# A change to a kernel

A Trainium2 kernel in raw Bass. Each change is traced through the code before it is run; then its result is given, and at the end why.

## The inputs

The reference program's inputs, by name, type and shape:

~~~text
r_dense_features: float32 [2048, 128]
ids: int32 [2048, 26]
tbl_0: float32 [1250, 128]
tbl_1: float32 [1250, 128]
tbl_2: float32 [12500, 128]
tbl_3: float32 [12500, 128]
tbl_4: float32 [12500, 128]
tbl_5: float32 [12500, 128]
tbl_6: float32 [1250, 128]
tbl_7: float32 [1250, 128]
tbl_8: float32 [1000, 128]
tbl_9: float32 [1000, 128]
tbl_10: float32 [1000, 128]
tbl_11: float32 [125000, 128]
tbl_12: float32 [1250, 128]
tbl_13: float32 [1000, 128]
tbl_14: float32 [1250, 128]
tbl_15: float32 [1250, 128]
tbl_16: float32 [12500, 128]
tbl_17: float32 [12500, 128]
tbl_18: float32 [1250, 128]
tbl_19: float32 [1000, 128]
tbl_20: float32 [12500, 128]
tbl_21: float32 [1000, 128]
tbl_22: float32 [12500, 128]
tbl_23: float32 [1250, 128]
tbl_24: float32 [1250, 128]
tbl_25: float32 [1250, 128]
W_top1: float32 [607, 512]
b_top1: float32 [512]
W_top2: float32 [512, 256]
b_top2: float32 [256]
W_top3: float32 [256, 1]
~~~

## The kernel

This version passes the check below.

~~~python
import numpy as np
import concourse.bass as bass
from concourse import mybir
from contextlib import ExitStack
F32 = mybir.dt.float32
F32R = mybir.dt.float32r
I32 = mybir.dt.int32
ACT = mybir.ActivationFunctionType
ALU = mybir.AluOpType
BATCH, DIM, TABLES = 2048, 128, 26
FEATURES = TABLES + 1
HID1, HID2 = 512, 256
PAIRS = FEATURES * (FEATURES - 1) // 2
P = 128
TILE, CHUNK_TILES = P, 2
TILES = BATCH // TILE
CHUNK = TILE * CHUNK_TILES
CHUNKS = BATCH // CHUNK
MEMBERS = 4
GROUPS = TILE // MEMBERS
CHUNK_GROUPS = GROUPS * CHUNK_TILES
GROUP_COLS = MEMBERS * FEATURES
BATCH_GROUPS = 4
GRAM_BATCHES = GROUPS // BATCH_GROUPS
TURNS = [([8, 9], 8), ([10, 13], 8), ([19, 21], 8), ([0, 1], 10)]
PICKED = [f for of_turn, _ in TURNS for f in of_turn]
PARTS_OF = {f: parts for of_turn, parts in TURNS for f in of_turn}
GATHERED = [f for f in range(TABLES) if f not in PICKED]
NT = len(TURNS)
PICK_ITEMS = [(turn, part) for turn, (_, parts) in enumerate(TURNS) for part in range(parts)]
PICKS = len(PICK_ITEMS)
PICK_END = [sum(parts for _, parts in TURNS[:turn + 1]) for turn in range(NT)]
PART_KINDS = sorted(set(PARTS_OF.values()))
PART_AT = {f: sum(PARTS_OF[g] for g in PICKED[:n]) for n, f in enumerate(PICKED)}
ALL_PARTS = sum(PARTS_OF[f] for f in PICKED)
RING = 4
ID_SLOTS = 6
UNIT_SIZES = [4, 4, 4, 3, 3]
NU = len(UNIT_SIZES)
UNIT_END = [sum(UNIT_SIZES[:u + 1]) for u in range(NU)]
UNITS = [GATHERED[UNIT_END[u] - UNIT_SIZES[u]:UNIT_END[u]] for u in range(NU)]
ROW_SLOTS = 5
PLACE = {f: 1 + n for n, f in enumerate(GATHERED + PICKED)}
EMB_SLOTS = 3
SHIFTS = (FEATURES - 1) // 2
PAIR_TILES = 3
PAIR_F = FEATURES // PAIR_TILES
PAIR_ROWS = SHIFTS * PAIR_F
WRAP_F = FEATURES - SHIFTS
H1_TILES, H2_TILES = HID1 // P, HID2 // P
ACCS = H1_TILES + H2_TILES + 1
LAST_K = [PAIR_TILES] * H1_TILES + [H1_TILES - 1] * H2_TILES + [H2_TILES - 1]
MLP_ITEMS = [(acc, k) for acc in range(ACCS) for k in range(LAST_K[acc] + 1)]
SPANS = [(c * CHUNK, CHUNK) for c in range(CHUNKS - 1)] + [((TILES - 2 + j) * TILE, TILE) for j in range(2)]
LAST_Q = len(SPANS) - 2
SCRATCH_DMAS = 2 * MEMBERS
ODD_PICKS, SECOND_PICKS = 5, 20
L1_ITEMS = [(acc, k) for acc, k in MLP_ITEMS if acc < H1_TILES]
L2_ITEMS = [(acc, k) for acc, k in MLP_ITEMS if H1_TILES <= acc < ACCS - 1]
L3_ITEMS = [(acc, k) for acc, k in MLP_ITEMS if acc == ACCS - 1]
def merge(*lists):
    keyed = [((n + 0.5) / len(x), i, v) for i, x in enumerate(lists) for n, v in enumerate(x)]
    return [v for _, _, v in sorted(keyed, key=lambda k: k[:2])]
def turn_tables(turn):
    n0 = PICKED.index(TURNS[turn][0][0])
    return range(n0, n0 + len(TURNS[turn][0]))
def columns(event):
    kind, which = event[0], event[1:]
    if kind == "pairs":
        return 0
    if kind == "gram":
        return 4 * BATCH_GROUPS * GROUP_COLS
    if kind == "pick":
        return 2 * len(TURNS[PICK_ITEMS[which[1]][0]][0]) * CHUNK
    q, (acc, k) = which
    return (3 if acc < H1_TILES and k > 0 else 4) * SPANS[q][1]
def layers(q):
    return [[("mlp", q, m) for m in of_layer] for of_layer in (L1_ITEMS, L2_ITEMS, L3_ITEMS)]
def filler(t):
    gram = [("gram", t - 1, b) for b in range(GRAM_BATCHES)]
    if t % 2 == 0:
        first = ODD_PICKS if t > 2 else SECOND_PICKS
        picks = [("pick", t // 2, n) for n in range(first, PICKS)]
        return picks[:2] + gram + picks[2:]
    c = (t + 1) // 2
    first = ODD_PICKS if t > 1 else SECOND_PICKS
    picks = [("pick", c, n) for n in range(first)] if c < CHUNKS else []
    if t == 1:
        return picks[:2] + gram + picks[2:]
    q = (t - 3) // 2
    one, two, three = layers(q)
    split = [("pairs", q, k) for k in range(PAIR_TILES)]
    return picks[:1] + split + gram + one + picks[1:3] + two + picks[3:] + three
def schedule():
    out = [("table", n) for n in turn_tables(0)]
    for u in range(NU):
        out.append(("unit", 0, u))
        if u < NT:
            picks = [("pick", 0, n) for n in range(PICK_END[u - 1] if u else 0, PICK_END[u])]
            tables = [("table", n) for n in turn_tables(u + 1)] if u + 1 < NT else []
            out += picks[:2] + tables + picks[2:]
    out.append(("weights",))
    for t in range(1, TILES):
        items = filler(t)
        total = sum(columns(x) for x in items)
        done, u = 0, 0
        for x in items:
            out.append(x)
            done += columns(x)
            while u < NU - 1 and done * UNIT_END[-1] >= total * UNIT_END[u]:
                out.append(("unit", t, u))
                u += 1
        out += [("unit", t, v) for v in range(u, NU)]
    out += [("gram", TILES - 1, b) for b in range(GRAM_BATCHES)] + [("write",)]
    for q in range(LAST_Q, LAST_Q + 2):
        out += [("pairs", q, k) for k in range(PAIR_TILES)] + sum(layers(q), [])
    return out
def one_hots_at(event):
    if event[0] != "pick":
        return []
    i = PICKS * event[1] + event[2] + RING
    return [i] if i < PICKS * CHUNKS else []
def build(nc, gathered_ids, picked_ids, x_t, x_p, tables, w_pairs, w_dense_a, w_dense_b, b1, w2, b2, w3, eye, row_of, out):
    ids_t = gathered_ids.rearrange("(t p) f -> p t f", p=P)
    picked_ids_c = picked_ids.rearrange("n (c m) -> c n m", m=CHUNK)
    events = schedule()
    scratch = nc.dram_tensor("gram_scratch", [2, FEATURES + SHIFTS, FEATURES, MEMBERS, CHUNK_GROUPS], F32).ap()
    last_scratch = nc.dram_tensor("last_scratch", [2, FEATURES + SHIFTS, FEATURES, MEMBERS, GROUPS], F32).ap()
    with ExitStack() as ctx:
        def sb(name, shape, dt=F32):
            return ctx.enter_context(nc.sbuf_tensor(name, shape, dt))
        def pb(name):
            return ctx.enter_context(nc.psum_tensor(name, [P, 512], F32))
        def sem(name):
            return ctx.enter_context(nc.semaphore(name))
        index = sb("index", [P, TILES, len(GATHERED)], I32)
        rows = sb("rows", [P, ROW_SLOTS, 4, DIM])
        x_tile = sb("x_tile", [P, 2, TILE])
        emb = sb("emb", [P, EMB_SLOTS, GROUPS, FEATURES, MEMBERS])
        halves = sb("halves", [P, 2, ALL_PARTS * DIM], F32R)
        row_sb = sb("row_sb", [P, len(PART_KINDS), max(PART_KINDS)])
        ids_sb = sb("ids_sb", [P, ID_SLOTS, 2 * CHUNK], I32)
        one_hot = sb("one_hot", [P, RING, 2 * CHUNK], F32R)
        gram = sb("gram", [P, MEMBERS, FEATURES, CHUNK_GROUPS])
        raw_pairs = sb("raw_pairs", [PAIR_ROWS, PAIR_TILES, CHUNK])
        pairs = sb("pairs", [PAIR_ROWS, 2, PAIR_TILES, CHUNK], F32R)
        wp = sb("wp", [PAIR_ROWS, 2, PAIR_TILES, HID1], F32R)
        x_mlp = sb("x_mlp", [P, CHUNK])
        wx_sb = sb("wx_sb", [P, HID1])
        w2_sb = sb("w2_sb", [P, H1_TILES, HID2])
        w3_sb = sb("w3_sb", [P, H2_TILES])
        b1_sb = sb("b1_sb", [P, H1_TILES])
        b2_sb = sb("b2_sb", [P, H2_TILES])
        eye_sb = sb("eye_sb", [P, P])
        hidden = sb("hidden", [P, H1_TILES + H2_TILES, CHUNK])
        h1, h2 = hidden[:, 0:H1_TILES], hidden[:, H1_TILES:]
        y_row = h1[0:1, 0, :]
        gram_flat = gram[:].rearrange("r s g q -> r (s g q)")
        tile_cols = MEMBERS * FEATURES * GROUPS
        last_gram = [gram_flat[:, j * tile_cols:(j + 1) * tile_cols].rearrange(
            "r (s g q) -> r s g q", s=MEMBERS, g=FEATURES) for j in range(2)]
        spare = emb[:, EMB_SLOTS - 1].rearrange("d q f s -> d (q f s)")
        raw_tables = []
        for f in PICKED:
            home, first = (spare, TURNS[NT - 1][0][0]) if f in TURNS[NT - 1][0] else (gram_flat, PICKED[0])
            at = (PART_AT[f] - PART_AT[first]) * DIM
            raw_tables.append(home[:, at:at + PARTS_OF[f] * DIM])
        raw_wp = hidden[0:PAIR_ROWS].rearrange("r m n -> r (m n)").rearrange("r (k n) -> r k n", k=PAIR_TILES)
        wxb_at = PART_AT[TURNS[NT - 1][0][0]] * DIM
        wxb_sb = gram_flat[:, wxb_at:wxb_at + HID1]
        unit_ps = [pb(f"unit_ps{i}") for i in range(2)]
        gram_ps = [pb(f"gram_ps{i}") for i in range(2)]
        mlp_ps = [pb(f"mlp_ps{i}") for i in range(2)]
        turn_ps = [pb(f"turn_ps{i}") for i in range(2)]
        index_in = [sem(f"index_in{i}") for i in range(2)]
        ids_in = [sem(f"ids_in{i}") for i in range(ID_SLOTS)]
        table_in = [sem(f"table_in{n}") for n in range(len(PICKED))]
        high_split, low_split = sem("high_split"), sem("low_split")
        row_in, eye_in, wp_in, weights_in = sem("row_in"), sem("eye_in"), sem("wp_in"), sem("weights_in")
        wp_high, wp_split, dense_summed = sem("wp_high"), sem("wp_split"), sem("dense_summed")
        x_in, x_placed = [sem(f"x_in{i}") for i in range(2)], sem("x_placed")
        gathered = [sem(f"gathered{i}") for i in range(ROW_SLOTS)]
        unit_ready, unit_taken = sem("unit_ready"), sem("unit_taken")
        one_hot_ready, one_hot_used, turn_taken = sem("one_hot_ready"), sem("one_hot_used"), sem("turn_taken")
        gram_ready, gram_taken = sem("gram_ready"), sem("gram_taken")
        scratch_out, last_out = sem("scratch_out"), sem("last_out")
        x_mlp_in, pairs_in = sem("x_mlp_in"), [sem(f"pairs_in{k}") for k in range(PAIR_TILES)]
        pairs_high, pairs_split = sem("pairs_high"), sem("pairs_split")
        mlp_ready, mlp_taken, y_out = sem("mlp_ready"), sem("mlp_taken"), sem("y_out")
        WEIGHT_DMAS = 6
        def table_half(half, n):
            at = PART_AT[PICKED[n]] * DIM
            return halves[:, half, at:at + PARTS_OF[PICKED[n]] * DIM]
        def emb_place(t, place, n):
            return emb[:, t % EMB_SLOTS, :, place:place + n, :].rearrange("d q f s -> d f q s")
        def landed(n):
            return 16 * sum(UNIT_SIZES[m % NU] for m in range(n % ROW_SLOTS, n + 1, ROW_SLOTS))
        def write_members(engine, own, to, members, written):
            for s in members:
                engine.dma_start(to[0:FEATURES, :, s], own[s:GROUP_COLS:MEMBERS, s]).then_inc(written, 16)
                engine.dma_start(to[FEATURES:, WRAP_F:, s],
                                 own[s:MEMBERS * SHIFTS:MEMBERS, s, WRAP_F:]).then_inc(written, 16)
        block = ctx.enter_context(nc.Block())
        @block.sync
        def _(sp):
            def load_ids(c, turn):
                n = NT * c + turn
                if n >= ID_SLOTS:
                    before, of = divmod(n - ID_SLOTS, NT)
                    sp.wait_ge(one_hot_ready, PICKS * before + PICK_END[of])
                n0, n1 = turn_tables(turn)[0], turn_tables(turn)[-1] + 1
                sp.dma_start(ids_sb[:, n % ID_SLOTS, :].rearrange("p (a m) -> p a m", m=CHUNK),
                             picked_ids_c[c][n0:n1].unsqueeze(0).broadcast_to([P, n1 - n0, CHUNK])
                             ).then_inc(ids_in[n % ID_SLOTS], 16)
            def load_table(n):
                f = PICKED[n]
                sp.dma_start(raw_tables[n], tables[f].rearrange("(p r) d -> p (r d)", r=PARTS_OF[f])
                             ).then_inc(table_in[n], 16)
            def load_x(t):
                if t >= 2:
                    sp.wait_ge(x_placed, t - 1)
                sp.dma_start(x_tile[:, t % 2, :], x_t[:, t * TILE:(t + 1) * TILE]).then_inc(x_in[t % 2], 16)
            def read_pairs(of, groups, col):
                n = MEMBERS * groups
                row = FEATURES * n
                for k in range(PAIR_TILES):
                    first = of[1 + PAIR_F * k, PAIR_F * k, 0, :]
                    src = bass.AP(tensor=first.tensor, offset=first.offset,
                                  ap=[[row, SHIFTS], [row + n, PAIR_F], [1, n]])
                    sp.dma_start(raw_pairs[:, k, col:col + n], src
                                 ).then_inc(pairs_in[k], 16)
            def bounce(c):
                sp.wait_ge(gram_taken, GRAM_BATCHES * CHUNK_TILES * (c + 1))
                write_members(sp, gram, scratch[c % 2], range(MEMBERS), scratch_out)
                if c:
                    sp.wait_ge(mlp_ready, ACCS * (c - 1) + H1_TILES)
                sp.dma_start(x_mlp[:, :], x_p[:, c * CHUNK:(c + 1) * CHUNK]).then_inc(x_mlp_in, 16)
                sp.wait_ge(scratch_out, 16 * SCRATCH_DMAS * (c + 1))
                read_pairs(scratch[c % 2], CHUNK_GROUPS, 0)
            def bounce_tile(j):
                sp.wait_ge(gram_taken, GRAM_BATCHES * (TILES - 1 + j))
                write_members(sp, last_gram[j], last_scratch[j], range(2) if j else range(MEMBERS),
                              last_out if j else scratch_out)
                if j == 0:
                    sp.wait_ge(mlp_ready, ACCS * (LAST_Q - 1) + H1_TILES)
                    sp.dma_start(x_mlp[:, :], x_p[:, (CHUNKS - 1) * CHUNK:]).then_inc(x_mlp_in, 16)
                if j == 0:
                    sp.wait_ge(scratch_out, 16 * SCRATCH_DMAS * CHUNKS)
                else:
                    sp.wait_ge(last_out, 16 * SCRATCH_DMAS)
                    for k in range(PAIR_TILES):
                        sp.wait_ge(pairs_in[k], 16 * CHUNKS)
                read_pairs(last_scratch[j], GROUPS, j * TILE)
            def store(q):
                at, n = SPANS[q]
                sp.wait_ge(mlp_taken, ACCS * (q + 1))
                sp.dma_start(out[0:1, at:at + n], y_row[:, 0:n]).then_inc(y_out, 16)
            sp.dma_start(index[:, 0, :], ids_t[:, 0, :]).then_inc(index_in[0], 16)
            for turn in range(NT):
                for n in turn_tables(turn):
                    load_table(n)
                load_ids(0, turn)
                if turn == 0:
                    sp.dma_start(index[:, 1:, :], ids_t[:, 1:, :]).then_inc(index_in[1], 16)
            for t in range(2):
                load_x(t)
            sp.dma_start(raw_wp, w_pairs).then_inc(wp_in, 16)
            for n in range(NT, ID_SLOTS):
                load_ids(*divmod(n, NT))
            for dst, src in ((wx_sb[:], w_dense_a), (wxb_sb, w_dense_b), (w2_sb[:], w2), (w3_sb[:], w3),
                             (b1_sb[:], b1), (b2_sb[:], b2)):
                sp.dma_start(dst, src).then_inc(weights_in, 16)
            for t in range(1, TILES):
                if t + 1 < TILES:
                    load_x(t + 1)
                if t % 2:
                    if t < TILES - 1:
                        load_ids((t + 1) // 2, NT - 2)
                        load_ids((t + 1) // 2, NT - 1)
                    if t == TILES - 1:
                        bounce_tile(0)
                        store(LAST_Q - 1)
                else:
                    bounce(t // 2 - 1)
                    if t >= 4:
                        store(t // 2 - 2)
                    if t // 2 + 1 < CHUNKS:
                        load_ids(t // 2 + 1, 0)
                        load_ids(t // 2 + 1, 1)
            bounce_tile(1)
            store(LAST_Q)
            store(LAST_Q + 1)
            sp.wait_ge(y_out, 16 * len(SPANS))
        @block.gpsimd
        def _(pool):
            for t in range(TILES):
                if t < 2:
                    pool.wait_ge(index_in[t], 16)
                for u, unit in enumerate(UNITS):
                    n = NU * t + u
                    if n >= ROW_SLOTS:
                        pool.wait_ge(unit_ready, n - ROW_SLOTS + 1)
                    for a, f in enumerate(unit):
                        nc.gpsimd.indirect_dma_start(
                            out=rows[:, n % ROW_SLOTS, a, :], out_offset=None, in_=tables[f],
                            in_offset=bass.IndirectOffsetOnAxis(ap=index[:, t, PLACE[f] - 1:PLACE[f]], axis=0),
                        ).then_inc(gathered[n % ROW_SLOTS], 16)
        @block.tensor
        def _(pe):
            def unit(t, u):
                n = NU * t + u
                pe.wait_ge(gathered[n % ROW_SLOTS], landed(n))
                if n >= 2:
                    pe.wait_ge(unit_taken, n - 1)
                for a in range(UNIT_SIZES[u]):
                    last = nc.tensor.transpose(unit_ps[n % 2][:, a * TILE:(a + 1) * TILE],
                                               rows[:, n % ROW_SLOTS, a, :], eye_sb[:, :])
                last.then_inc(unit_ready, 1)
            def gram_batch(t, b):
                if b == 0:
                    pe.wait_ge(unit_taken, NU * (t + 1))
                    pe.wait_ge(x_placed, t + 1)
                    pe.wait_ge(turn_taken, NT * (t // CHUNK_TILES + 1))
                n = GRAM_BATCHES * t + b
                if n >= 2:
                    pe.wait_ge(gram_taken, n - 1)
                for a in range(BATCH_GROUPS):
                    q = b * BATCH_GROUPS + a
                    group = emb[:, t % EMB_SLOTS, q].rearrange("d f s -> d (f s)")
                    last = nc.tensor.matmul(gram_ps[n % 2][0:GROUP_COLS, a * GROUP_COLS:(a + 1) * GROUP_COLS],
                                            group, group, start=True, stop=True)
                last.then_inc(gram_ready, 1)
            def pick(c, n):
                turn, part = PICK_ITEMS[n]
                of_turn, parts = TURNS[turn]
                if part == 0:
                    if c == 0:
                        pe.wait_ge(low_split, turn_tables(turn)[-1] + 1)
                    if NT * c + turn >= 2:
                        pe.wait_ge(turn_taken, NT * c + turn - 1)
                pe.wait_ge(one_hot_ready, PICKS * c + n + 1)
                for a, f in enumerate(of_turn):
                    at = (PART_AT[f] + part) * DIM
                    for half in range(2):
                        last = nc.tensor.matmul(
                            turn_ps[(NT * c + turn) % 2][:, a * CHUNK:(a + 1) * CHUNK], halves[:, half, at:at + DIM],
                            one_hot[:, (PICKS * c + n) % RING, a * CHUNK:(a + 1) * CHUNK],
                            start=(part == 0 and a == 0 and half == 0),
                            stop=(part == parts - 1 and a == len(of_turn) - 1 and half == 1),
                            skip_group_check=True)
                last.then_inc(one_hot_used, 1)
            def products(q, acc, k):
                at, n = SPANS[q]
                col = TILE if q == LAST_Q + 1 else 0
                if acc < H1_TILES:
                    m = slice(acc * P, (acc + 1) * P)
                    if k == 0:
                        return [(wx_sb[:, m], x_mlp[:, col:col + n])]
                    high, low = pairs[:, 0, k - 1, col:col + n], pairs[:, 1, k - 1, col:col + n]
                    return [(wp[:, 0, k - 1, m], high), (wp[:, 0, k - 1, m], low), (wp[:, 1, k - 1, m], high)]
                if acc < H1_TILES + H2_TILES:
                    m = acc - H1_TILES
                    return [(w2_sb[:, k, m * P:(m + 1) * P], h1[:, k, 0:n])]
                return [(w3_sb[:, k:k + 1], h2[:, k, 0:n])]
            def mlp_item(q, acc, k):
                done = ACCS * q
                if acc == 0 and k == 0:
                    pe.wait_ge(x_mlp_in, 16 * (min(q, LAST_Q) + 1))
                    if q == 0:
                        pe.wait_ge(weights_in, 16 * WEIGHT_DMAS)
                        pe.wait_ge(dense_summed, 1)
                        pe.wait_ge(wp_split, 1)
                if acc == 0 and k > 0:
                    pe.wait_ge(pairs_split, PAIR_TILES * q + k)
                if k == 0 and done + acc >= 2:
                    pe.wait_ge(mlp_taken, done + (acc if acc in (H1_TILES, ACCS - 1) else acc - 1))
                n = SPANS[q][1]
                o = mlp_ps[(done + acc) % 2][0:(1 if acc == ACCS - 1 else P), 0:n]
                pieces = products(q, acc, k)
                for i, (lhs, rhs) in enumerate(pieces):
                    last = nc.tensor.matmul(o, lhs, rhs, start=(k == 0 and i == 0),
                                            stop=(k == LAST_K[acc] and i == len(pieces) - 1))
                if k == LAST_K[acc]:
                    last.then_inc(mlp_ready, 1)
            pe.wait_ge(eye_in, 16)
            for kind, *which in events:
                if kind == "unit":
                    unit(*which)
                elif kind == "gram":
                    gram_batch(*which)
                elif kind == "pick":
                    pick(*which)
                elif kind == "mlp":
                    mlp_item(which[0], *which[1])
        @block.scalar
        def _(act):
            def take_unit(t, u):
                n, size = NU * t + u, UNIT_SIZES[u]
                if u == 0:
                    if t == EMB_SLOTS - 1:
                        act.wait_ge(low_split, len(PICKED))
                    if t >= EMB_SLOTS:
                        act.wait_ge(gram_ready, GRAM_BATCHES * (t - EMB_SLOTS + 1))
                act.wait_ge(unit_ready, n + 1)
                nc.scalar.copy(emb_place(t, PLACE[UNITS[u][0]], size),
                               unit_ps[n % 2][:, 0:size * TILE].rearrange("d (f q s) -> d f q s", f=size, s=MEMBERS)
                               ).then_inc(unit_taken, 1)
                if u == NU - 1:
                    act.wait_ge(x_in[t % 2], 16 * (t // 2 + 1))
                    nc.scalar.copy(emb_place(t, 0, 1)[:, 0],
                                   x_tile[:, t % 2, :].rearrange("d (q s) -> d q s", s=MEMBERS)).then_inc(x_placed, 1)
            def take_batch(t, b):
                n = GRAM_BATCHES * t + b
                act.wait_ge(gram_ready, n + 1)
                last = t >= TILES - CHUNK_TILES
                if b == 0 and t % CHUNK_TILES == 0 and t:
                    act.wait_ge(scratch_out, 16 * SCRATCH_DMAS * (t // CHUNK_TILES))
                if n == 0:
                    act.wait_ge(low_split, turn_tables(NT - 1)[0])
                    act.wait_ge(dense_summed, 1)
                to = last_gram[t % CHUNK_TILES] if last else gram
                q0 = b * BATCH_GROUPS + (0 if last else t % CHUNK_TILES * GROUPS)
                nc.scalar.copy(to[0:GROUP_COLS, :, :, q0:q0 + BATCH_GROUPS],
                               gram_ps[n % 2][0:GROUP_COLS, 0:BATCH_GROUPS * GROUP_COLS].rearrange(
                                   "r (q g s) -> r s g q", q=BATCH_GROUPS, s=MEMBERS)).then_inc(gram_taken, 1)
            def take_turn(c, turn):
                size, place = len(TURNS[turn][0]), PLACE[TURNS[turn][0][0]]
                act.wait_ge(one_hot_used, PICKS * c + PICK_END[turn])
                if c == 1 and turn == 0:
                    act.wait_ge(low_split, len(PICKED))
                if c and turn == 0:
                    act.wait_ge(gram_ready, GRAM_BATCHES * (CHUNK_TILES * c + 2 - EMB_SLOTS))
                src = turn_ps[(NT * c + turn) % 2][:, 0:size * CHUNK].rearrange(
                    "d (f j q s) -> d f j q s", f=size, j=CHUNK_TILES, s=MEMBERS)
                for j in range(CHUNK_TILES):
                    last = nc.scalar.copy(emb_place(CHUNK_TILES * c + j, place, size), src[:, :, j])
                last.then_inc(turn_taken, 1)
            def take_acc(q, acc):
                act.wait_ge(mlp_ready, ACCS * q + acc + 1)
                n = SPANS[q][1]
                src = mlp_ps[(ACCS * q + acc) % 2]
                if acc == 0 and q:
                    act.wait_ge(y_out, 16 * q)
                if acc == 0 and q == 0:
                    act.wait_ge(wp_split, 1)
                if acc < H1_TILES:
                    nc.scalar.activation(h1[:, acc, 0:n], src[:, 0:n], ACT.Relu,
                                         bias=b1_sb[:, acc:acc + 1]).then_inc(mlp_taken, 1)
                elif acc < ACCS - 1:
                    m = acc - H1_TILES
                    nc.scalar.activation(h2[:, m, 0:n], src[:, 0:n], ACT.Relu,
                                         bias=b2_sb[:, m:m + 1]).then_inc(mlp_taken, 1)
                else:
                    nc.scalar.copy(y_row[:, 0:n], src[0:1, 0:n]).then_inc(mlp_taken, 1)
            act.dma_start(row_sb[:], row_of).then_inc(row_in, 16)
            act.dma_start(eye_sb[:, :], eye).then_inc(eye_in, 16)
            def cast_table(n):
                act.wait_ge(table_in[n], 16)
                nc.scalar.copy(table_half(0, n), raw_tables[n]).then_inc(high_split, 1)
            for kind, *which in events:
                if kind == "table":
                    cast_table(*which)
                elif kind == "unit":
                    take_unit(*which)
                elif kind == "gram":
                    take_batch(*which)
                elif kind == "pick" and which[1] + 1 in PICK_END:
                    take_turn(which[0], PICK_END.index(which[1] + 1))
                elif kind == "mlp" and which[1][1] == LAST_K[which[1][0]]:
                    take_acc(which[0], which[1][0])
                elif kind == "write":
                    act.wait_ge(gram_taken, GRAM_BATCHES * TILES)
                    write_members(act, last_gram[1], last_scratch[1], range(2, MEMBERS), last_out)
        @block.vector
        def _(dve):
            def build_one_hot(i):
                c, n = divmod(i, PICKS)
                turn, part = PICK_ITEMS[n]
                of_turn, parts = TURNS[turn]
                slot = (NT * c + turn) % ID_SLOTS
                if part == 0:
                    dve.wait_ge(ids_in[slot], 16 * ((NT * c + turn) // ID_SLOTS + 1))
                if i >= RING:
                    dve.wait_ge(one_hot_used, i + 1 - RING)
                size = len(of_turn) * CHUNK
                kind = PART_KINDS.index(parts)
                nc.vector.tensor_scalar(one_hot[:, i % RING, 0:size], ids_sb[:, slot, 0:size],
                                        row_sb[:, kind, part:part + 1], None, ALU.is_equal).then_inc(one_hot_ready, 1)
            def split_table(n):
                dve.wait_ge(high_split, n + 1)
                nc.vector.tensor_tensor(table_half(1, n), raw_tables[n],
                                        table_half(0, n).bitcast(F32), ALU.subtract).then_inc(low_split, 1)
            def split_weights():
                dve.wait_ge(weights_in, 16 * WEIGHT_DMAS)
                nc.vector.tensor_tensor(wx_sb[:, :], wx_sb[:, :], wxb_sb, ALU.add).then_inc(dense_summed, 1)
                dve.wait_ge(wp_in, 16)
                nc.vector.tensor_copy(wp[:, 0], raw_wp).then_inc(wp_high, 1)
                dve.wait_ge(wp_high, 1)
                nc.vector.tensor_tensor(wp[:, 1], raw_wp, wp[:, 0].bitcast(F32),
                                        ALU.subtract).then_inc(wp_split, 1)
            def split_pairs(q, k):
                n = SPANS[q][1]
                col = TILE if q == LAST_Q + 1 else 0
                whole, high = raw_pairs[:, k, col:col + n], pairs[:, 0, k, col:col + n]
                dve.wait_ge(pairs_in[k], 16 * (q + 1))
                nc.vector.tensor_copy(high, whole).then_inc(pairs_high, 1)
                dve.wait_ge(pairs_high, PAIR_TILES * q + k + 1)
                nc.vector.tensor_tensor(pairs[:, 1, k, col:col + n], whole, high.bitcast(F32),
                                        ALU.subtract).then_inc(pairs_split, 1)
            dve.wait_ge(row_in, 16)
            for i in range(RING):
                build_one_hot(i)
            for event in events:
                for i in one_hots_at(event):
                    build_one_hot(i)
                if event[0] == "table":
                    split_table(event[1])
                elif event[0] == "weights":
                    split_weights()
                elif event[0] == "pairs":
                    split_pairs(*event[1:])
def pair_rows():
    feature_at = [0] + [1 + f for f in GATHERED + PICKED]
    index = {}
    for i in range(FEATURES):
        for j in range(i + 1, FEATURES):
            index[i, j] = len(index)
    found = np.zeros((PAIR_ROWS, PAIR_TILES), np.int64)
    for k in range(PAIR_TILES):
        for d in range(SHIFTS):
            for n in range(PAIR_F):
                f = PAIR_F * k + n
                a, b = feature_at[f], feature_at[(f + d + 1) % FEATURES]
                found[d * PAIR_F + n, k] = index[min(a, b), max(a, b)]
    return found
def sample_order():
    order = []
    for at, n in SPANS:
        order += [at + MEMBERS * q + s for s in range(MEMBERS) for q in range(n // MEMBERS)]
    return np.array(order)
def kernel(**inputs):
    import concourse.bacc as bacc
    from concourse.bass_utils import run_bass_kernel_spmd
    a = {k: np.ascontiguousarray(v) for k, v in inputs.items()}
    w1 = a["W_top1"]
    order = sample_order()
    row_of = np.zeros((P, len(PART_KINDS), max(PART_KINDS)), np.float32)
    for kind, parts in enumerate(PART_KINDS):
        row_of[:, kind, :parts] = np.arange(P * parts).reshape(P, parts)
    arrays = {
        "gathered_ids": np.ascontiguousarray(a["ids"][:, GATHERED]),
        "picked_ids": np.ascontiguousarray(a["ids"][:, PICKED].T),
        "x_t": np.ascontiguousarray(a["r_dense_features"].T),
        "x_p": np.ascontiguousarray(a["r_dense_features"][order].T),
        "w_pairs": np.ascontiguousarray(w1[DIM:DIM + PAIRS][pair_rows()]),
        "w_dense_a": np.ascontiguousarray(w1[:DIM]),
        "w_dense_b": np.ascontiguousarray(w1[DIM + PAIRS:]),
        "b1": np.ascontiguousarray(a["b_top1"].reshape(H1_TILES, P).T),
        "w2": np.ascontiguousarray(a["W_top2"].reshape(H1_TILES, P, HID2).transpose(1, 0, 2)),
        "b2": np.ascontiguousarray(a["b_top2"].reshape(H2_TILES, P).T),
        "w3": np.ascontiguousarray(a["W_top3"].reshape(H2_TILES, P).T),
        "eye": np.eye(P, dtype=np.float32),
        "row_of": row_of,
    }
    for f in range(TABLES):
        table = a[f"tbl_{f}"]
        if f in PICKED:
            blank = np.zeros((P * PARTS_OF[f] - table.shape[0], DIM), np.float32)
            table = np.concatenate([table, blank])
        arrays[f"tbl_{f}"] = table
    nc = bacc.Bacc("TRN2", target_bir_lowering=False, num_devices=1)
    ap = {k: nc.dram_tensor(k, v.shape, mybir.dt.from_np(v.dtype), kind="ExternalInput").ap()
          for k, v in arrays.items()}
    out = nc.dram_tensor("y", (1, BATCH), F32, kind="ExternalOutput").ap()
    build(nc, ap["gathered_ids"], ap["picked_ids"], ap["x_t"], ap["x_p"], [ap[f"tbl_{f}"] for f in range(TABLES)],
          ap["w_pairs"], ap["w_dense_a"], ap["w_dense_b"], ap["b1"], ap["w2"], ap["b2"], ap["w3"], ap["eye"],
          ap["row_of"], out)
    r = run_bass_kernel_spmd(nc, [arrays], core_ids=[0])
    y = np.asarray(r.results[0]["y"]).reshape(BATCH)
    return y[np.argsort(order)].reshape(BATCH, 1)
~~~

## The check

Each version is built for the chip and then run in the instruction-level simulator with its race detector on. The run must end, and the outputs must be finite and agree with the reference within bounds. A version can fail by a data race, a semaphore race, a deadlock, NaN or inf, wrong values, a read of memory that it has not written, or a refusal by the build. The simulator fills memory that was never written with NaN and refuses most reads of bytes that still belong to an earlier tile.

## Change 1, to the kernel above

~~~diff
--- before.py
+++ after.py
@@ -54,7 +54,7 @@
 SPANS = [(c * CHUNK, CHUNK) for c in range(CHUNKS - 1)] + [((TILES - 2 + j) * TILE, TILE) for j in range(2)]
 LAST_Q = len(SPANS) - 2
 SCRATCH_DMAS = 2 * MEMBERS
-ODD_PICKS, SECOND_PICKS = 5, 20
+ODD_PICKS, SECOND_PICKS = 12, 20
 L1_ITEMS = [(acc, k) for acc, k in MLP_ITEMS if acc < H1_TILES]
 L2_ITEMS = [(acc, k) for acc, k in MLP_ITEMS if H1_TILES <= acc < ACCS - 1]
 L3_ITEMS = [(acc, k) for acc, k in MLP_ITEMS if acc == ACCS - 1]
@@ -138,7 +138,7 @@
         x_tile = sb("x_tile", [P, 2, TILE])
         emb = sb("emb", [P, EMB_SLOTS, GROUPS, FEATURES, MEMBERS])
         halves = sb("halves", [P, 2, ALL_PARTS * DIM], F32R)
-        row_sb = sb("row_sb", [P, len(PART_KINDS), max(PART_KINDS)])
+        row_sb = sb("row_sb", [P, len(PART_KINDS) * max(PART_KINDS)])
         ids_sb = sb("ids_sb", [P, ID_SLOTS, 2 * CHUNK], I32)
         one_hot = sb("one_hot", [P, RING, 2 * CHUNK], F32R)
         gram = sb("gram", [P, MEMBERS, FEATURES, CHUNK_GROUPS])
@@ -168,7 +168,8 @@
         raw_wp = hidden[0:PAIR_ROWS].rearrange("r m n -> r (m n)").rearrange("r (k n) -> r k n", k=PAIR_TILES)
         wxb_at = PART_AT[TURNS[NT - 1][0][0]] * DIM
         wxb_sb = gram_flat[:, wxb_at:wxb_at + HID1]
-        unit_ps = [pb(f"unit_ps{i}") for i in range(2)]
+        unit_ps = pb("unit_ps")
+        row_ps = pb("row_ps")[:, 0:len(PART_KINDS) * max(PART_KINDS)]
         gram_ps = [pb(f"gram_ps{i}") for i in range(2)]
         mlp_ps = [pb(f"mlp_ps{i}") for i in range(2)]
         turn_ps = [pb(f"turn_ps{i}") for i in range(2)]
@@ -176,7 +177,7 @@
         ids_in = [sem(f"ids_in{i}") for i in range(ID_SLOTS)]
         table_in = [sem(f"table_in{n}") for n in range(len(PICKED))]
         high_split, low_split = sem("high_split"), sem("low_split")
-        row_in, eye_in, wp_in, weights_in = sem("row_in"), sem("eye_in"), sem("wp_in"), sem("weights_in")
+        row_in, row_placed, eye_in, wp_in, weights_in = sem("row_in"), sem("row_placed"), sem("eye_in"), sem("wp_in"), sem("weights_in")
         wp_high, wp_split, dense_summed = sem("wp_high"), sem("wp_split"), sem("dense_summed")
         x_in, x_placed = [sem(f"x_in{i}") for i in range(2)], sem("x_placed")
         gathered = [sem(f"gathered{i}") for i in range(ROW_SLOTS)]
@@ -281,12 +282,12 @@
                         bounce_tile(0)
                         store(LAST_Q - 1)
                 else:
+                    if t // 2 + 1 < CHUNKS:
+                        load_ids(t // 2 + 1, 0)
+                        load_ids(t // 2 + 1, 1)
                     bounce(t // 2 - 1)
                     if t >= 4:
                         store(t // 2 - 2)
-                    if t // 2 + 1 < CHUNKS:
-                        load_ids(t // 2 + 1, 0)
-                        load_ids(t // 2 + 1, 1)
             bounce_tile(1)
             store(LAST_Q)
             store(LAST_Q + 1)
@@ -310,10 +311,10 @@
             def unit(t, u):
                 n = NU * t + u
                 pe.wait_ge(gathered[n % ROW_SLOTS], landed(n))
-                if n >= 2:
-                    pe.wait_ge(unit_taken, n - 1)
+                if n >= 1:
+                    pe.wait_ge(unit_taken, n)
                 for a in range(UNIT_SIZES[u]):
-                    last = nc.tensor.transpose(unit_ps[n % 2][:, a * TILE:(a + 1) * TILE],
+                    last = nc.tensor.transpose(unit_ps[:, a * TILE:(a + 1) * TILE],
                                                rows[:, n % ROW_SLOTS, a, :], eye_sb[:, :])
                 last.then_inc(unit_ready, 1)
             def gram_batch(t, b):
@@ -403,7 +404,7 @@
                         act.wait_ge(gram_ready, GRAM_BATCHES * (t - EMB_SLOTS + 1))
                 act.wait_ge(unit_ready, n + 1)
                 nc.scalar.copy(emb_place(t, PLACE[UNITS[u][0]], size),
-                               unit_ps[n % 2][:, 0:size * TILE].rearrange("d (f q s) -> d f q s", f=size, s=MEMBERS)
+                               unit_ps[:, 0:size * TILE].rearrange("d (f q s) -> d f q s", f=size, s=MEMBERS)
                                ).then_inc(unit_taken, 1)
                 if u == NU - 1:
                     act.wait_ge(x_in[t % 2], 16 * (t // 2 + 1))
@@ -452,7 +453,7 @@
                                          bias=b2_sb[:, m:m + 1]).then_inc(mlp_taken, 1)
                 else:
                     nc.scalar.copy(y_row[:, 0:n], src[0:1, 0:n]).then_inc(mlp_taken, 1)
-            act.dma_start(row_sb[:], row_of).then_inc(row_in, 16)
+            act.dma_start(row_sb[:], row_of.rearrange("p k n -> p (k n)")).then_inc(row_in, 16)
             act.dma_start(eye_sb[:, :], eye).then_inc(eye_in, 16)
             def cast_table(n):
                 act.wait_ge(table_in[n], 16)
@@ -483,9 +484,10 @@
                 if i >= RING:
                     dve.wait_ge(one_hot_used, i + 1 - RING)
                 size = len(of_turn) * CHUNK
-                kind = PART_KINDS.index(parts)
-                nc.vector.tensor_scalar(one_hot[:, i % RING, 0:size], ids_sb[:, slot, 0:size],
-                                        row_sb[:, kind, part:part + 1], None, ALU.is_equal).then_inc(one_hot_ready, 1)
+                at = PART_KINDS.index(parts) * max(PART_KINDS) + part
+                nc.vector.tensor_tensor(one_hot[:, i % RING, 0:size], ids_sb[:, slot, 0:size],
+                                        row_ps[:, at:at + 1].broadcast_to([P, size]),
+                                        ALU.is_equal).then_inc(one_hot_ready, 1)
             def split_table(n):
                 dve.wait_ge(high_split, n + 1)
                 nc.vector.tensor_tensor(table_half(1, n), raw_tables[n],
@@ -508,6 +510,8 @@
                 nc.vector.tensor_tensor(pairs[:, 1, k, col:col + n], whole, high.bitcast(F32),
                                         ALU.subtract).then_inc(pairs_split, 1)
             dve.wait_ge(row_in, 16)
+            nc.vector.tensor_copy(row_ps, row_sb[:, :]).then_inc(row_placed, 1)
+            dve.wait_ge(row_placed, 1)
             for i in range(RING):
                 build_one_hot(i)
             for event in events:
~~~

### Trace

1. Hunks in order.
 - `ODD_PICKS` 5 → 12: moves picks between odd and even tiles in `schedule()`.
 - `row_sb` becomes `[P, 20]`, where the two part kinds (8, 10) times 10 give 20.
 - `unit_ps` becomes one bank; `row_ps` takes a bank and is sliced to 20 columns.
 - New semaphore `row_placed`.
 - The SP even-`t` branch: `load_ids(t // 2 + 1, 0)` and `(…, 1)` move ahead of `bounce` and `store`.
 - PE `unit`: wait becomes `unit_taken, n` for n ≥ 1, output in the single bank.
 - Scalar `take_unit`: reads the single bank.
 - Scalar DMA of `row_of` is flattened.
 - Vector `build_one_hot`: `tensor_scalar` with a pointer scalar becomes `tensor_tensor` with a PSUM broadcast.
 - Vector start: copy of `row_sb` to `row_ps`, with a wait on `row_placed`.

2. PICKS = 8+8+8+10 = 34 and PICK_END = 8, 16, 24, 34. Is each pick still issued once, in order? Chunk 0: all 34 in the prologue. t=1: chunk 1, 0..19; t=2: 20..33 (t > 2 is false, so SECOND_PICKS). t=3: chunk 2, 0..11; t=4: 12..33. t=13: chunk 7, 0..11; t=14: 12..33; t=15 gives c=8, so none. The sequence is complete and ascending, so `one_hots_at` (i+4) also ascends, up to 34·8−1.

3. Turn 0's last pick, n=7, now falls in odd t=2c−1 instead of even t. Does `take_turn(c, 0)` overwrite an emb slot still read by a gram? It writes tiles 2c and 2c+1. For c=2, t=3: slots 1 and 2, last held by tiles 1 and 2. The wait is `gram_ready, GRAM_BATCHES * (CHUNK_TILES * c + 2 - EMB_SLOTS)` = 8·3 = 24, covering tiles 0..2. Gram 2 is in filler(3), placed as `picks[:1] + split + gram + one + picks[1:3] + two + picks[3:]`; pick 7 is in `picks[3:]`, after the gram on PE and on Scalar. For c=7, t=13: wait 8·13 = 104, tiles 0..12, and gram 12 is in filler(13) before pick 7. Both safe and reachable.

4. Turn banks: turn 1 of chunk c now starts at n=8 within the odd tile. PE waits `turn_taken, NT * c + turn - 1` = 4c, so turn 4c−1, the previous user of bank 1, has been read. That take is at pick 33 of the preceding even tile. Turn 1 is left part-accumulated at n=11 and resumes at 12 in the even tile; its bank receives nothing else between, since units, grams and MLP have their own banks. The Trainium skill on PSUM says a `first_mm` clears bits only in its own bank and quadrants, so the open group survives.

5. Are the ids there in time? Odd tile t builds one-hots through 11+4 = 15, all turn 0 or 1 of chunk c=(t+1)/2; SP iteration t−1 loads these. One-hot 16 (turn 2) is built at pick 12, in tile t+1, with ids loaded in SP iteration t. That iteration starts with `load_x(t+1)`, which waits for x_placed ≥ t, that is tile t−1; then `load_ids` n=4c+2 waits on turn 4(c−1), finished earlier. No later event is needed.

6. The moved loads, t=2: n=8 and 9, slots 2 and 3, wait on turns 2 and 3 of chunk 0: one_hot_ready 24 and 34. t=4: n=12, 13 wait for 34+24 and 68; chunk 1's one-hots are all built by tile 2's picks. t=12: n=28, 29 wait for turns 22, 23, chunk 5, ending in tile 10. Each is met before the x_placed wait above it implies tile t−1, so `bounce` is not held in a cycle. Could ids be overwritten too soon? `one_hot_ready` increments on completion of the instruction that read the slot, and Vector's `ids_in` wait preceded it, so increments of successive loads on one `ids_in` stay ordered.

7. `bounce(t//2−1)` still precedes what depends on it: pairs q = (t'−3)//2 at t' = t+1, and take_batch of tile t in filler(t+1). It needs gram t−1 in filler(t), which comes before those. Vector stops in split_pairs at odd t' after pick 0, but SP's remaining waits there concern earlier fillers. No loop appears.

8. PSUM count: unit 1, row 1, gram 2, mlp 2, turn 2: 8 banks of 2 KiB, exactly the 8 available. `row_sb` keeps 80 bytes per partition. One semaphore is added to roughly fifty.

9. Single unit bank: unit n=0 has no wait. n=1 waits unit_taken ≥ 1: unit 0's copy has finished. n=5 (tile 1, u=0): 5. n=79: 79. Scalar's copy n waits unit_ready n+1. PE write and Scalar read of the bank thus alternate, with no collision. Can PE at unit n wait on something behind it? Scalar's copy of n−1 is at an earlier event, and Scalar events before it wait only on earlier PE events (gram of tile t−3 for u=0), on x loads (SP iteration t−1, first action), or on scratch writes from step 7. In the prologue, Scalar's next-turn casts follow unit 0's copy or wait only on table loads. Closed by `pe.wait_ge(unit_taken, n)`.

10. `row_of.rearrange("p k n -> p (k n)")`: host shape (128, 2, 10) is contiguous, flattened to 20 columns, equal to `row_sb`. All 20 are initialised, since the host starts from zeros. `at` = kind·10 + part: maximum 10+9 = 19, in range; kind 0 gives 0..7. Values match the former `[kind, part]`.

11. The new copy: Vector fp32 SBUF to PSUM, a legal 4-byte write. It follows `row_in` ≥ 16, and `row_placed` ≥ 1 is awaited before the first read, which same-engine order alone would not secure according to the Trainium skill's Vector page. Only Vector ever touches that bank, so no PSUM collision with PE or Scalar can occur.

12. Is the new `tensor_tensor` legal? Inputs: int32 in SBUF and fp32 in PSUM with step 0 over 512 columns (the AP is `[P,1]` broadcast to `[P,size]`). The PSUM page permits one PSUM tensor input to a Vector instruction; there is exactly one. Both start at partition 0. Vector converts integers to fp32, exact below 2^24; row numbers reach 1279. The argument order (out, in0, in1, op) matches `split_table`. Output stays F32R with exact 0 or 1, so PE's F32R operands keep a rounding producer. The Trainium skill does not name a rule on two different input dtypes here; its Vector page describes the integer conversion generally, and nothing printed restricts it.

13. One-hot ring reuse: the `one_hot_used, i + 1 - RING` wait and the `one_hot_ready` increment are retained on the replacement. The removed pointer scalar carried no wait of its own.

14. Weighing: schedule, slots, banks and counts all close. The riskiest new access is the broadcast read of `row_ps` by `tensor_tensor` with an int32 partner; ordering is closed by `dve.wait_ge(row_placed, 1)` and legality by the single PSUM operand. A builder objection to mixed dtypes is the residual risk. Forecast: the version should pass.

Verdict before the run: it passes the check (chance of passing: 85 in 100).

### Result

The version passed the check. It also gave the right result on a Trainium2 chip.

## Why change 1 passed

A near version failed with a data race:

~~~text
PsumBankConflict: PSUM bank conflict (core 0): PE WRITE(gram_ps1) and the earlier DVE READ(gram_ps1) both use PSUM bank 3, partitions 0-31, and nothing orders them: the earlier instruction is DVE instruction #47 and engine PE is only synchronized with DVE instructions through #45.
Prior Instruction I-5161 : DVE TensorTensor wait:S[one_hot_used]>=34 out=[dt.float32r@one_hot_set+512:[[2048, 128], [1, 512]]] in=[dt.int32@ids_sb_set+2048:[[3072, 128], [1, 512]], dt.float32@gram_ps1_set+435:[[512, 128], [0, 512]]] op=AluOpType.is_equal  update:S[one_hot_ready]++1
[cut]
~~~

From that version to this one:

~~~diff
--- before.py
+++ after.py
@@ -169,8 +169,8 @@
         wxb_at = PART_AT[TURNS[NT - 1][0][0]] * DIM
         wxb_sb = gram_flat[:, wxb_at:wxb_at + HID1]
-        unit_ps = [pb(f"unit_ps{i}") for i in range(2)]
+        unit_ps = pb("unit_ps")
+        row_ps = pb("row_ps")[:, 0:len(PART_KINDS) * max(PART_KINDS)]
         gram_ps = [pb(f"gram_ps{i}") for i in range(2)]
         mlp_ps = [pb(f"mlp_ps{i}") for i in range(2)]
-        row_ps = gram_ps[1][:, BATCH_GROUPS * GROUP_COLS:BATCH_GROUPS * GROUP_COLS + len(PART_KINDS) * max(PART_KINDS)]
         turn_ps = [pb(f"turn_ps{i}") for i in range(2)]
         index_in = [sem(f"index_in{i}") for i in range(2)]
@@ -312,8 +312,8 @@
                 n = NU * t + u
                 pe.wait_ge(gathered[n % ROW_SLOTS], landed(n))
-                if n >= 2:
-                    pe.wait_ge(unit_taken, n - 1)
+                if n >= 1:
+                    pe.wait_ge(unit_taken, n)
                 for a in range(UNIT_SIZES[u]):
-                    last = nc.tensor.transpose(unit_ps[n % 2][:, a * TILE:(a + 1) * TILE],
+                    last = nc.tensor.transpose(unit_ps[:, a * TILE:(a + 1) * TILE],
                                                rows[:, n % ROW_SLOTS, a, :], eye_sb[:, :])
                 last.then_inc(unit_ready, 1)
@@ -405,5 +405,5 @@
                 act.wait_ge(unit_ready, n + 1)
                 nc.scalar.copy(emb_place(t, PLACE[UNITS[u][0]], size),
-                               unit_ps[n % 2][:, 0:size * TILE].rearrange("d (f q s) -> d f q s", f=size, s=MEMBERS)
+                               unit_ps[:, 0:size * TILE].rearrange("d (f q s) -> d f q s", f=size, s=MEMBERS)
                                ).then_inc(unit_taken, 1)
                 if u == NU - 1:
~~~

The change puts the row numbers in PSUM, where Vector reads `row_ps` for every one-hot. The Trainium skill's PSUM page sets the rule: two engines must not use one bank and 32-partition quadrant at once, even at disjoint columns.

In the near version `row_ps` was the tail of `gram_ps[1]`, after the 432 columns of `BATCH_GROUPS * GROUP_COLS`. The message shows the read at `gram_ps1_set+435`, with `one_hot_used>=34`: that is i = 37, chunk 1, part 3. A PE write to `gram_ps1` conflicts with it in bank 3. `gram_batch` waits only on semaphores that Scalar raises, such as `gram_taken`, so no line of it waits for Vector's latest read; the message has PE synchronized only through DVE #45, while the read is #47.

Here `row_ps = pb("row_ps")[...]` has its own bank. Only Vector touches it: one copy, then `dve.wait_ge(row_placed, 1)`, then reads.

The bank comes from the second unit buffer: unit 1, row 1, gram 2, mlp 2 and turn 2 make 8. With one unit bank, `pe.wait_ge(unit_taken, n)` makes PE wait for Scalar's copy n−1, and Scalar waits `unit_ready, n + 1`, so the two alternate. The old wait `n - 1` on the single bank was not run.

The trace in hindsight. The forecast was right, for the real reason. Steps 8, 9 and 11 decided it: eight banks, strict alternation on the unit bank, and only Vector on the row bank.

Step 5 is false for t=1: "Odd tile t builds one-hots through 11+4 = 15". Tile 1 issues picks 0..19 and builds through 23, reaching turn 2, whose ids come in SP iteration 1; its turns 0 and 1 are loaded before the loop. Step 4's stop "at n=11" likewise fails for chunk 1, which stops at 19. Step 3's "now falls in odd t=2c−1 instead of even t" holds only from chunk 2 on: with `SECOND_PICKS` at 20, chunk 1's pick 7 was in tile 1 before the change too.

Step 9 is false in "wait only on earlier PE events" and its list: `take_acc` also waits `y_out, 16 * q`, for an earlier store, and Scalar waits for Vector at `low_split`, `dense_summed` and `wp_split`.

The result settles step 12's doubt about an int32 operand beside an fp32 PSUM broadcast: it built and ran right.

To carry over. When an operand moves into PSUM, list every engine that uses its bank, not just its columns, and when a double buffer is given up to free that bank, check that the writer's wait now covers the immediately preceding read.
